# A change to a kernel

A Trainium2 kernel in Tile for eight cores. Each change is traced through the code before it is run; then its result is given, and at the end why.

## The inputs

From the reference program:

~~~python
kernel_name = 'mk_adj_preln_d4_adj_128_52b722'
~~~

The reference program's inputs, by name, type and shape, before any split over the cores:

~~~text
x: bfloat16 [3327, 128]
adj: bfloat16 [3327, 3327]
L0_gnn_Wq: bfloat16 [1024, 128]
L0_gnn_Wk: bfloat16 [1024, 128]
L0_gnn_Wv: bfloat16 [1024, 128]
L0_gnn_Wo: bfloat16 [128, 1024]
L1_gnn_embed: bfloat16 [128, 128]
L1_gnn_layer: bfloat16 [256, 128]
L1_gnn_embed_bias: bfloat16 [128]
L1_gnn_layer_bias: bfloat16 [128]
L2_gnn_weight: bfloat16 [128, 128]
L2_gnn_bias: bfloat16 [128]
L3_gnn_W_in: bfloat16 [128, 128]
L3_gnn_W_out: bfloat16 [128, 128]
~~~

## The kernel

This version passes the check below. Parts that the changes do not touch are left out, as marked.

~~~python
import math
import concourse.bass as bass
from concourse import mybir
from concourse.masks import make_identity
BF = mybir.dt.bfloat16
FP = mybir.dt.float32
A = mybir.AluOpType
F = mybir.ActivationFunctionType
AX = mybir.AxisListType
N = 3327
NB = 416
MT = 26
RL = 448
HS = 17
BLK = [(512 * i, 512) for i in range(6)] + [(3072, 256)]
GT = RL * 128 + 3328
SCALE = 128 ** -0.5
def input_shard_spec():
    return {}
def kernel(tc, ins, outs):
    nc = tc.nc
    x, adj, out = ins["x"], ins["adj"], outs[0]
    pid = nc.partition_id()
    def pool(name, bufs, **kw):
        cm = tc.tile_pool(name=name, bufs=bufs, **kw)
        return cm, cm.__enter__()
    dram_cm, dram = pool("dram", 1, space=bass.MemoryType.DRAM)
    const_cm, const = pool("const", 1)
    psS_cm, psS = pool("psS", 2, space=bass.MemoryType.PSUM)
    psA_cm, psA = pool("psA", 1, space=bass.MemoryType.PSUM)
    accs = [psA.tile([128, 512], FP, name=f"acc{i}") for i in range(2)]
    par = [0]
    qpl, kpl = (dram.tile([8, GT], BF, name=n) for n in ("qpl", "kpl"))
    vfl = dram.tile([GT * 8], BF, name="vfl")
    opl = dram.tile([9, 53376], FP, name="opl")
    edr = [dram.tile([8, 128, MT * w // 8], BF, name=f"edr{b}") for b, (_, w) in enumerate(BLK)]
    def S3(dt=FP):
        if dt == FP:
            return psS.tile([128, 3, 512], FP, name="S")
        return psS.tile([128, 3, 1024], BF, name="S")
    def aux(dt=FP):
        t = accs[1 - par[0]]
        return t[:] if dt == FP else t[:].bitcast(BF)
# ... lines 44 to 48 left out
    ident = const.tile([128, 128], BF, name="ident")
    WoT = const.tile([128, 8, 128], BF, name="WoT")
    xo = const.tile([104, 4, 128], BF, name="xo")
    x1 = const.tile([104, 4, 128], FP, name="x1")
    mhalf = const.tile([128, 4], FP, name="mhalf")
    att_cm, att = pool("att", 1)
    V_sb = att.tile([128, HS, MT, 9], BF, name="V_sb")
    kq_cm, kq = pool("kq", 2)
    eb_cm, ebp = pool("eb", 2)
    pb_cm, pb = pool("pb", 3)
    ob_cm, obp = pool("ob", 2)
    esh_cm, esp = pool("eshare", 1)
    an52, mine = {}, {}
    def eprep_load(b, eng=nc.sync):
        n0, w = BLK[b]
        r = w // 8
        an = esp.tile([64, 3328], BF, name="an52")
        nc.vector.memset(an[:r, 3327:3328], -30000.0)
        r0 = pid * r + n0
        if b < len(BLK) - 1:
            eng.dma_start(out=an[:r, :N], in_=adj[bass.ds(r0, r), :])
        else:
            eng.dma_start(out=an[:r - 1, :N], in_=adj[bass.ds(r0, r - 1), :])
            eng.dma_start(out=an[r - 1:r, :N], in_=adj[bass.ds(nc.s_assert_within(r0 + r - 1 - is7, 0, N - 1), 1), :])
        an52[b] = an
    def eprep_half(b, k):
        r = BLK[b][1] // 8
        st = {}
        def tr(i0, i1):
            if i0 == 0:
                st["ps"] = aux(BF)
                if k == 0:
                    mine[b] = esp.tile([128, MT, r], BF, name="mine")
            av = an52[b][:].rearrange("n (p t) -> n t p", t=MT)
            for i in range(i0, i1):
                nc.tensor.transpose(st["ps"][:, r * i:r * i + r], av[:r, 13 * k + i, :], ident[:r, :r])
        def ex():
            nc.scalar.activation(mine[b][:, 13 * k:13 * k + 13, :].rearrange("p t n -> p (t n)"), st["ps"][:, :13 * r], F.Exp, scale=2.0)
        return [lambda i=i: tr(i, min(i + 2, 13)) for i in range(0, 13, 2)] + [ex]
    def bcast(parts):
        with tc.collective(replica_groups=[list(range(8))], shared_outs=[p[0] for p in parts], sems=len(parts)) as cc:
            for p, recv in zip(parts, cc.sems):
                inc = cc.remote_dma_broadcast_einops(p[1], p[2], remote_sem=recv, repeat=p[3])
                cc.wait_inc(recv, inc if isinstance(inc, int) else 16, acquire=[p[0]])
    def flat(m):
        return m.rearrange("p t n -> p (t n)")
    def eprep_send(b):
        bcast([(edr[b][:], edr[b][:], flat(mine[b][:]), "R p f -> S R p f")])
    def new_E(b):
        r = BLK[b][1] // 8
        return ebp.tile([128, 8 * MT * 64], BF, name="E")[:, :8 * MT * r].rearrange("p (r t n) -> p r t n", r=8, t=MT)
    def load_E(b):
        E = new_E(b)
        nc.sync.dma_start(out=E.rearrange("p r t n -> p r (t n)"), in_=edr[b][:, :, :].rearrange("r p f -> p r f"))
        return E
    def load_heads(s):
        K = kq.tile([128, 3328], BF, name="K")
        Q = kq.tile([128, 3328], BF, name="Q")
        nc.vector.memset(K[:, 3327:3328], 0.0)
        nc.vector.memset(Q[:, 3327:3328], 0.0)
        Vr = kq.tile([128, 4, MT * 8], BF, name="Vr")
        nc.vector.memset(Vr[96:128, :, 200:208], 0.0)
        o = off0 + 3327 * 4 * s
        for g in range(4):
            nc.sync.dma_start(out=K[32 * g:32 * g + 8, :N], in_=kpl[:, bass.ds(o + 3327 * g, N)])
            nc.sync.dma_start(out=Q[32 * g:32 * g + 8, :N], in_=qpl[:, bass.ds(o + 3327 * g, N)])
        vv = vfl[bass.ds(o * 8, 4 * N * 8)].rearrange("(g f) -> g f", g=4)
        nc.sync.dma_start(out=Vr[:127, :, :], in_=vv[:, :127 * 208].rearrange("g (p f) -> p g f", p=127))
        nc.sync.dma_start(out=Vr[127:128, :, :200], in_=vv[None, :, 127 * 208:])
        nc.vector.tensor_copy(V_sb[:, 4 * s:4 * s + 4, :, 0:8], Vr[:].rearrange("p g (t e) -> p g t e", e=8))
        return K, Q
    with tc.tile_pool(name="pro", bufs=1) as pro, tc.tile_pool(name="pro2", bufs=3) as pro2, tc.tile_pool(name="pro3", bufs=6) as pro3:
        xr = pro.tile([112, 4, 128], BF, name="xr")
# ... lines 122 to 124 left out
        for wname in ("L0_gnn_Wk", "L0_gnn_Wq", "L0_gnn_Wv"):
            wn[wname] = pro2.tile([128, 8, 128], BF, name="wn")
# ... lines 127 to 129 left out
        z = pro.tile([128, 208], BF, name="z")
# ... lines 131 to 135 left out
        ps = S3(BF)
        for wi, wname in enumerate(("L0_gnn_Wk", "L0_gnn_Wq", "L0_gnn_Wv")):
            wt = pro.tile([128, 1024], BF, name=wname + "T")
# ... lines 139 to 145 left out
        hT = pro.tile([128, 4, 112], BF, name="hT")
        ps = aux(BF)
# ... lines 148 to 150 left out
        par[0] = 1
        for fn in eprep_half(0, 0):
            fn()
        E = new_E(0)
        m0 = mine[0]
        def store_nat(wi, a, nat):
            if wi < 2:
                dst = (kpl, qpl)[wi]
                nc.sync.dma_start(out=dst[:, 112 * a * 128:112 * (a + 1) * 128].rearrange("h (r w) -> r h w", w=128), in_=nat[:].rearrange("p (h w) -> p h w", h=8))
            else:
                nc.sync.dma_start(out=vfl[112 * a * 1024:112 * (a + 1) * 1024].rearrange("(r f) -> r f", f=1024), in_=nat[:])
        WN = ("L0_gnn_Wk", "L0_gnn_Wq", "L0_gnn_Wv")
        def project(a):
            for wi, wname in enumerate(WN):
                ps = S3()
                for hf in range(2):
                    nc.tensor.matmul(ps[:112, hf, :], hT[:, a, :], wT[wname][:, 512 * hf:512 * hf + 512], start=True, stop=True)
                nat = pro3.tile([112, 1024], BF, name="nat")
                if (3 * a + wi) % 2:
                    nc.vector.tensor_copy(nat[:].rearrange("p (b f) -> p b f", b=2), ps[:112, 0:2, :])
                else:
                    nc.scalar.copy(nat[:].rearrange("p (b f) -> p b f", b=2), ps[:112, 0:2, :])
                store_nat(wi, a, nat)
        project(0)
        project(1)
        par[0] = 0
        for fn in eprep_half(0, 1):
            fn()
        bcast([(E[:, :, 0:13, :], E[:, :, 0:13, :].rearrange("p r t n -> p r (t n)"), flat(m0[:, 0:13, :]), "R p f -> S p R f"),
               (E[:, :, 13:26, :], E[:, :, 13:26, :].rearrange("p r t n -> p r (t n)"), flat(m0[:, 13:26, :]), "R p f -> S p R f")])
        nc.gpsimd.memset(V_sb[:, :, :, 8:9], 1.0)
        KQ = load_heads(0)
        natq = {}
        def project_steps(a):
            steps = []
            for wi, wname in enumerate(WN):
                for hf in range(2):
                    def mm(wi=wi, wname=wname, hf=hf):
                        p = aux()
                        if hf == 0:
                            natq[wi] = pro3.tile([112, 1024], BF, name="nat")
                        nc.tensor.matmul(p[:112, :], hT[:, a, :], wT[wname][:, 512 * hf:512 * hf + 512], start=True, stop=True)
                        nc.vector.tensor_copy(natq[wi][:, 512 * hf:512 * hf + 512], p[:112, :])
                        if hf == 1:
                            store_nat(wi, a, natq[wi])
                    steps.append([mm, lambda: None])
            return steps
        def zero_tails():
            for dst in (qpl, kpl):
                nc.sync.dma_start(out=dst[:, RL * 128:].rearrange("h (p f) -> p h f", p=16), in_=z[:16, None, :].broadcast_to([16, 8, 208]))
            nc.sync.dma_start(out=vfl[RL * 1024:].rearrange("(p f) -> p f", p=128), in_=z[:])
        queue = []
        step_state = {"cur": [], "E": None, "KQ": None}
        def run_fill(left):
            cur = step_state["cur"]
            if not cur and queue:
                batch = queue[0]
                if callable(batch):
                    queue.pop(0)
                    batch()
                    return
                if len(batch) <= left:
                    queue.pop(0)
                    cur = step_state["cur"] = list(batch)
            if cur:
                cur.pop(0)()
        def attn(s, b, KQ, E):
            n0, w = BLK[b]
            r = w // 8
            acc = accs[par[0]]
            Kv = KQ[0][:].rearrange("e (p t) -> e t p", t=MT)
            Q = KQ[1]
            tw_ = 512 // w
            units = [(tp, h) for tp in range(MT // tw_) for h in range(4)]
            G = (len(units) + 2) // 3
            for gi in range(G):
                if gi >= 1:
                    run_fill(G - 1 - gi)
                grp = units[3 * gi:3 * gi + 3]
                L = len(grp)
                S = S3()
                for k, (tp, h) in enumerate(grp):
                    for j in range(tw_):
                        nc.tensor.matmul(S[:, k, w * j:w * j + w], Kv[32 * h:32 * h + 8, tw_ * tp + j, :], Q[32 * h:32 * h + 8, n0:n0 + w], start=True, stop=True)
                Pg = pb.tile([128, 3, 512], BF, name="Pg")
                nc.scalar.activation(Pg[:, :L, :], S[:, :L, :], F.Exp, scale=SCALE)
                Pm = pb.tile([128, 3, 512], BF, name="Pm")
                a = 0
                while a < L:
                    tp = grp[a][0]
                    e = a
                    while e < L and grp[e][0] == tp:
                        e += 1
                    for j in range(tw_):
                        nc.vector.tensor_tensor(
                            Pm[:, a:e, w * j:w * j + w].rearrange("p k (r n) -> p k r n", n=r), Pg[:, a:e, w * j:w * j + w].rearrange("p k (r n) -> p k r n", n=r),
                            E[:, None, :, tw_ * tp + j, :].broadcast_to([128, e - a, 8, r]), A.mult)
                    a = e
                for j in range(tw_):
                    for k, (tp, h) in enumerate(grp):
                        t = tw_ * tp + j
                        nc.tensor.matmul(acc[32 * h:32 * h + 9, :w], V_sb[:, 4 * s + h, t, :], Pm[:, k, w * j:w * j + w], start=(t == 0), stop=(t == MT - 1), tile_position=(0, 32 * h))
            ob = obp.tile([128, 512], FP, name="ob")
            nc.vector.tensor_copy(ob[:, :w], acc[:, :w])
            nn = min(w, N - n0)
            for g in range(4):
                o = 3327 * (4 * s + g) + n0
                nc.sync.dma_start(out=opl[:, o:o + nn], in_=ob[32 * g:32 * g + 9, :nn])
            par[0] ^= 1
        nblk = len(BLK)
        E1 = {}
        def send_direct(b):
            E1[b] = new_E(b)
            d = E1[b].rearrange("p r t n -> p r (t n)")
            bcast([(E1[b], d, flat(mine[b][:]), "R p f -> S p R f")])
        def store_E(b, E):
            nc.sync.dma_start(out=edr[b][:, :, :].rearrange("r p f -> p r f"), in_=E.rearrange("p r t n -> p r (t n)"))
        for b in range(nblk):
            queue.clear()
            if b == 0:
                queue += [lambda: eprep_load(1), lambda: None] + [eprep_half(1, 0), eprep_half(1, 1), lambda: send_direct(1), lambda: eprep_load(2)]
            if b == 1:
                queue += [lambda E=Eprev: store_E(0, E), eprep_half(2, 0), eprep_half(2, 1), lambda: eprep_send(2), lambda: eprep_load(3)]
                queue += project_steps(2)
                queue += [zero_tails]
            if b >= 2:
                if b == 2:
                    queue += [lambda E=Eprev: store_E(1, E)]
                if b + 1 < nblk:
                    queue += [eprep_half(b + 1, 0), eprep_half(b + 1, 1), lambda b=b: eprep_send(b + 1)]
                if b + 2 < nblk:
                    queue += [lambda b=b: eprep_load(b + 2)]
                if b == 2:
                    queue += project_steps(3)
                if b == 4:
                    queue += [lambda: step_state.__setitem__("KQ", load_heads(1))]
            Eprev = E
            attn(0, b, KQ, E)
            for q in queue:
                assert callable(q), (b, len(queue))
                q()
            if b == 0:
                E = E1[1]
            elif b + 1 < nblk:
                E = load_E(b + 1)
            else:
                E = load_E(0)
        KQ = step_state["KQ"]
    late_cm, late = pool("late", 1, side="right", reuse_waits="tile")
    adjT = late.tile([104, 32, NB], BF, name="adjT")
    adjc = late.tile([104, 32, NB], BF, name="adjc")
    ans = {}
    def own_rows(a):
        an = late.tile([104, 3328], BF, name="an")
        nc.vector.memset(an[:, 3327:3328], 0.0)
        if a < 3:
            nc.sync.dma_start(out=an[:, :N], in_=adj[bass.ds(pid * 416 + 104 * a, 104), :])
        else:
            nc.sync.dma_start(out=an[:103, :N], in_=adj[bass.ds(pid * 416 + 312, 103), :])
            nc.sync.dma_start(out=an[103:104, :N], in_=adj[bass.ds(lastrow, 1), :])
        ans[a] = an
    def adjT_piece(a, q):
        st = {}
        def tr(i):
            if i == 0:
                st["ps"] = aux(BF)
            nc.tensor.transpose(st["ps"][:104, 104 * i:104 * i + 104], ans[a][:, (q + i) * 104:(q + i) * 104 + 104], ident[:104, :104])
            if i == 7:
                nc.vector.tensor_copy(adjT[:, q:q + 8, 104 * a:104 * a + 104], st["ps"][:104, :832].rearrange("p (q n) -> p q n", q=8))
        return [lambda i=i: tr(i) for i in range(8)]
    def load_adjc():
        nc.gpsimd.memset(adjc[:, 31, :], 0.0)
        fl = ins["adj"][:, :].flatten()
        win = fl[bass.ds(pid * 416, 3326 * N)].rearrange("(m q) -> m q", q=N)
        nc.sync.dma_start(out=adjc[:, 0:31, :], in_=win[0:3224, 0:416].rearrange("(q p) n -> p q n", p=104))
        nc.sync.dma_start(out=adjc[:102, 31, :], in_=win[3224:3326, 0:416])
        nc.sync.dma_start(out=adjc[102:103, 31, 0:415], in_=fl[bass.ds(pid * 416 + 3326 * N, 415)][None, :])
    def load_wo():
        wo = late.tile([128, 128, 8], BF, name="wo", tag="wopx")
        nc.sync.dma_start(out=wo[:], in_=ins["L0_gnn_Wo"][:, :].rearrange("o (w h) -> o w h", h=8))
        for a in range(3):
            nc.sync.dma_start(out=xo[:, a, :], in_=x[bass.ds(pid * 416 + 104 * a, 104), :])
        nc.sync.dma_start(out=xo[:103, 3, :], in_=x[bass.ds(pid * 416 + 312, 103), :])
        nc.sync.dma_start(out=xo[103:104, 3, :], in_=x[bass.ds(lastrow, 1), :])
        wobox[0] = wo
    wobox = [None]
    def wo_steps():
        st = {}
        def tr(h):
            if h == 0:
                st["ps"] = aux(BF)
            nc.tensor.transpose(st["ps"][:, h * 128:h * 128 + 128], wobox[0][:, :, h], ident[:])
            if h == 7:
                nc.vector.tensor_copy(WoT[:].rearrange("p h w -> p (h w)"), st["ps"])
        return [lambda h=h: tr(h) for h in range(8)]
    lost = {}
    def l0_read(a):
        on = late.tile([104, 9, 128], FP, name="on")
        nc.sync.dma_start(out=on[:], in_=opl[:, bass.ds(pid * 16 + 104 * a * 128, 104 * 128)].rearrange("h (p w) -> p h w", w=128))
        rden = late.tile([104, 128], FP, name="rden")
        nc.vector.reciprocal(rden[:], on[:, 8, :])
        nn = late.tile([104, 8, 128], BF, name="nn")
        nc.vector.tensor_tensor(nn[:], on[:, 0:8, :], rden[:, None, :].broadcast_to([104, 8, 128]), A.mult)
        lost[a] = nn
    def l0_steps(a):
        st = {}
        def tr(h):
            if h == 0:
                st["ps"] = aux(BF)
            nc.tensor.transpose(st["ps"][:, 104 * h:104 * h + 104], lost[a][:, h, :], ident[:104, :104])
            if h == 7:
                st["OT"] = late.tile([128, 8, 104], BF, name="OT")
                nc.vector.tensor_copy(st["OT"][:].rearrange("p h r -> p (h r)"), st["ps"][:, :832])
        def mm(h):
            if h == 0:
                st["ps"] = aux()
            nc.tensor.matmul(st["ps"][:104, :128], st["OT"][:, h, :], WoT[:, h, :], start=(h == 0), stop=(h == 7))
            if h == 7:
                nc.vector.tensor_tensor(x1[:, a, :], xo[:, a, :], st["ps"][:104, :128], A.add)
        return [lambda h=h: tr(h) for h in range(8)] + [lambda h=h: mm(h) for h in range(8)]
    K4b = {}
    def load_extra():
        o = off0 + 3327 * 16
        K4 = late.tile([104, 3328], BF, name="an")
        nc.vector.memset(K4[:8, 3327:3328], 0.0)
        Q4 = late.tile([8, 128], BF, name="Q4")
        nc.sync.dma_start(out=K4[:8, :N], in_=kpl[:, bass.ds(o, N)])
        nc.sync.dma_start(out=Q4[:], in_=qpl[:, bass.ds(o, 128)])
        Vr = kq.tile([128, 4, MT * 8], BF, name="Vr")
        nc.sync.dma_start(out=Vr[:, 0, :], in_=vfl[bass.ds(o * 8, 3328 * 8)].rearrange("(p f) -> p f", p=128))
        nc.vector.tensor_copy(V_sb[:, 16, :, 0:8], Vr[:, 0, :].rearrange("p (t e) -> p t e", e=8))
        K4b[0] = (K4, Q4)
    def attn_extra(E):
        K4, Q4 = K4b[0]
        acc = accs[par[0]]
        Kv = K4[:8, :].rearrange("e (p t) -> e t p", t=MT)
        for t0 in range(0, MT, 12):
            nt = min(12, MT - t0)
            S = S3()
            Sf = S[:].rearrange("p b (u n) -> p (b u) n", n=128)
            for i in range(nt):
                nc.tensor.matmul(Sf[:, i, :], Kv[:, t0 + i, :], Q4[:, :], start=True, stop=True)
            Px = late.tile([128, 12, 128], BF, name="Px", tag="wopx")
            nc.scalar.activation(Px[:, :nt, :], Sf[:, :nt, :], F.Exp, scale=SCALE)
            for r in range(2):
                nc.vector.tensor_tensor(Px[:, :nt, 64 * r:64 * r + 64], Px[:, :nt, 64 * r:64 * r + 64], E[:, r, t0:t0 + nt, :], A.mult)
            for i in range(nt):
                t = t0 + i
                nc.tensor.matmul(acc[0:9, :128], V_sb[:, 16, t, :], Px[:, i, :], start=(t == 0), stop=(t == MT - 1), tile_position=(0, 0))
        ob = obp.tile([128, 512], FP, name="ob")
        nc.vector.tensor_copy(ob[0:32, :128], acc[0:32, :128])
        nc.sync.dma_start(out=opl[:, 53232:53360], in_=ob[0:9, :128])
        par[0] ^= 1
    tw = Tail(tc, ins, const)
    todo = [load_wo, wo_steps()]
    for a in range(4):
        todo += [lambda a=a: own_rows(a)] + [adjT_piece(a, 8 * q) for q in range(4)]
    todo += [load_adjc, load_extra, lambda: tw.weights(aux, ident, mhalf)]
    for s in range(1, 4):
        for b in range(nblk):
            queue.clear()
            Enext = {}
            last = s == 3 and b == nblk - 1
            if b == 1:
                queue.append(lambda s=s: l0_read(s - 1))
            if b == 2:
                queue.append(l0_steps(s - 1))
            if b == 3 and s < 3:
                queue.append(lambda s=s: step_state.__setitem__("KQ", load_heads(s + 1)))
            room = 34 if BLK[b][1] == 512 else 16
            used = sum(1 if callable(q) else len(q) for q in queue)
            while todo:
                c = 1 if callable(todo[0]) else len(todo[0])
                if used + c > room - 2 or (s == 1 and b == 0 and used + c > 10):
                    break
                queue.append(todo.pop(0))
                used += c
            if not last:
                Enext = load_E((b + 1) % nblk)
            attn(s, b, KQ, E)
            assert not queue and not step_state["cur"], (s, b, queue)
            if s == 3 and b == 0:
                attn_extra(E)
            if not last:
                E = Enext
        if s < 3:
            KQ = step_state["KQ"]
    assert not todo
    l0_read(3)
    for fn in l0_steps(3):
        fn()
    for cm in (esh_cm, ob_cm, pb_cm, eb_cm, kq_cm, att_cm):
        cm.__exit__(None, None, None)
    tw.run(out, S3, accs, ident, mhalf, x1, adjT, adjc)
    for cm in (late_cm, psA_cm, psS_cm, const_cm, dram_cm):
        cm.__exit__(None, None, None)
def layernorm_relu(nc, pool, xin, P, tag, mhalf):
    st = pool.tile([P, 4, 6], FP, name=tag + "st")
    ag = pool.tile([P, 4, 2], FP, name=tag + "ag")
# ... lines 450 to 453 left out
    ve = pool.tile([P, 4], FP, name=tag + "ve")
    nc.vector.tensor_scalar(ve[:], ag[:, :, 1], 1e-5, None, A.add)
    rstd = pool.tile([P, 4], FP, name=tag + "rstd")
    nc.gpsimd.tensor_tensor(rstd[:], ve[:], mhalf[:P, :], A.pow)
    y = pool.tile([P, 4, 128], FP, name=tag + "y")
    for a in range(4):
        nc.vector.tensor_scalar(y[:, a, :], xin[:, a, :], ag[:, a, 0:1], rstd[:, a:a + 1], A.subtract, A.mult)
    h = pool.tile([P, 4, 128], BF, name=tag + "h")
    nc.vector.tensor_scalar(h[:], y[:], 0.0, None, A.max)
    return h
class Tail:
    P = 104
    MAXT = 1.0 - 1e-6
    AT = 1.0 - 1e-7
    MN = 1.0 - 0.004
    def __init__(self, tc, ins, const):
        self.tc, self.nc, self.ins, self.const = tc, tc.nc, ins, const
        self.pool = const
        self.uid = 0
    def sm(self):
        self.uid += 1
        return self.pool.tile([self.P, 4], FP, name=f"s_{self.uid}")
    def big(self, n, d=FP):
        self.uid += 1
        return self.pool.tile([self.P, 4, 128], d, name=f"{n}_{self.uid}", tag=f"big_{n}")
    def ts(self, a, s1, s2, o0, o1=None):
        r = self.sm()
        if o1 is None:
            self.nc.vector.tensor_scalar(r[:], a[:], s1, None, o0)
        else:
            self.nc.vector.tensor_scalar(r[:], a[:], s1, s2, o0, o1)
        return r
    def tt(self, a, b, o=A.mult):
        r = self.sm()
        self.nc.vector.tensor_tensor(r[:], a[:], b[:], o)
        return r
    def stt(self, a, s, b, o0, o1):
        r = self.sm()
        self.nc.vector.scalar_tensor_tensor(r[:], a[:], s, b, o0, o1)
        return r
    def rec(self, a):
        r = self.sm()
        self.nc.vector.reciprocal(r[:], a[:])
        return r
    def bc(self, s):
        return s[:, :, None].broadcast_to([self.P, 4, 128])
    def b4(self, b):
        return b[:, None, :].broadcast_to([self.P, 4, 128])
    def y4(self, y):
        return y[:, 0:1].broadcast_to([self.P, 4])
    def rnorm(self, ss, floor):
        c = self.ts(ss, floor, None, A.max)
        r = self.sm()
        self.nc.gpsimd.tensor_tensor(r[:], c[:], self.mh[:self.P, :], A.pow)
        return r, self.tt(c, r)
    def act(self, v, f, **kw):
        r = self.sm()
        self.nc.scalar.activation(r[:], v[:], f, **kw)
        return r
    def preload(self, f, after):
        d = self.sm()
        self.nc.scalar.activation(d[:, 0:1], after[:, 0:1], f, bias=1.0, scale=0.0)
    def artanh2(self, v, hi):
        c = self.ts(v, hi, None, A.min)
        p = self.act(c, F.Ln, bias=1.0, scale=1.0)
        m = self.act(c, F.Ln, bias=1.0, scale=-1.0)
        return self.tt(p, m, A.subtract)
    def sumsq(self, a):
        r = self.sm()
        w = self.big("sqw")
        for i in range(4):
            self.nc.scalar.activation(w[:, i, :], a[:, i, :], F.Square, accum_out=r[:, i:i + 1])
        return r
    def dotb(self, a, b):
        w = self.big("dotw")
        self.nc.vector.tensor_tensor(w[:], a, self.b4(b), A.mult)
        r = self.sm()
        self.nc.vector.tensor_reduce(r[:], w[:], axis=AX.X, op=A.add)
        return r
    def mobius(self, ss, db, g, y2, eps, mul):
        t = self.stt(g, 2.0, db[:], A.mult, A.mult)
        x2 = self.tt(self.tt(g, g), ss)
        cA = self.stt(t, 1.0, self.y4(y2), A.add, A.add)
        d = self.stt(x2, y2[:, 0:1], t[:], A.mult, A.add)
        rd = self.rec(self.ts(d, 1.0, eps, A.add, A.max))
        cB = self.ts(x2, -1.0, 1.0, A.mult, A.add)
        gm = g if mul is None else self.tt(g, mul)
        return self.tt(self.tt(cA, gm), rd), self.tt(cB, rd)
    def lincomb(self, dst, o, c1, b, c2, plus=None):
        t2 = self.big("lc2")
        self.nc.vector.tensor_tensor(t2[:], self.b4(b), self.bc(c2), A.mult)
        if plus is not None:
            self.nc.vector.tensor_tensor(t2[:], t2[:], plus, A.add)
        for a in range(4):
            self.nc.vector.scalar_tensor_tensor(dst[:, a, :], o[:, a, :], c1[:, a:a + 1], t2[:, a, :], A.mult, A.add)
    def weights(self, aux, ident, mhalf):
        nc, const, P = self.nc, self.const, self.P
        self.mh = mhalf
        self.pool = const
        def load_w(name, rows):
            t = const.tile([128, rows // 128, 128], BF, name=name + "sb")
            nc.sync.dma_start(out=t[:], in_=self.ins[name][:, :].rearrange("(a p) d -> p a d", p=128))
            return t
        self.emb = load_w("L1_gnn_embed", 128)
        self.lay = load_w("L1_gnn_layer", 256)
        self.w3i = load_w("L3_gnn_W_in", 128)
        self.w3o = load_w("L3_gnn_W_out", 128)
        w2n = load_w("L2_gnn_weight", 128)
        self.w2T = const.tile([128, 128], BF, name="w2T")
        ps = aux(BF)
        nc.tensor.transpose(ps[:, 0:128], w2n[:, 0, :], ident[:])
        nc.vector.tensor_copy(self.w2T[:], ps[:, 0:128])
        def bias_row(name):
            b16 = const.tile([P, 128], BF, name=name + "b16")
            nc.sync.dma_start(out=b16[:], in_=self.ins[name][None, :].broadcast_to([P, 128]))
            b = const.tile([P, 128], FP, name=name + "b")
            nc.vector.tensor_copy(b[:], b16[:])
            return b, self.sq_row(b, name)
        self.be, self.be2 = bias_row("L1_gnn_embed_bias")
        self.bl, self.bl2 = bias_row("L1_gnn_layer_bias")
        b2, b22 = bias_row("L2_gnn_bias")
        b22p = self.sm()
        nc.vector.tensor_copy(b22p[:], self.y4(b22))
        r, n = self.rnorm(b22p, 1e-30)
        bs = self.tt(self.ts(self.act(n, F.Tanh), self.MN, None, A.min), r)
        self.hb = const.tile([P, 128], FP, name="hb")
        nc.vector.tensor_scalar(self.hb[:], b2[:], bs[:, 0:1], None, A.mult)
        self.hb2 = self.sq_row(self.hb, "hb")
    def sq_row(self, b, name):
        w = self.const.tile([self.P, 128], FP, name=name + "w")
        self.nc.vector.tensor_tensor(w[:], b[:], b[:], A.mult)
        y2 = self.const.tile([self.P, 1], FP, name=name + "y2")
        self.nc.vector.tensor_reduce(y2[:], w[:], axis=AX.X, op=A.add)
        return y2
    def run(self, out, S3, accs, ident, mhalf, x1, adjT, adjc):
        with self.tc.tile_pool(name="tail", bufs=1, reuse_waits="tile") as tp:
            self.pool = tp
            self.run_(out, S3, accs, ident, mhalf, x1, adjT, adjc, tp)
    def run_(self, out, S3, accs, ident, mhalf, x1, adjT, adjc, tp):
        nc, tc, P = self.nc, self.tc, self.P
        tt, ts, stt, rec, bc = self.tt, self.ts, self.stt, self.rec, self.bc
        def psum4():
            return S3()[:P, 0, :].rearrange("p (a d) -> p a d", a=4)
        def transpose4(src, name):
            ps = accs[0][:].bitcast(BF)
            for a in range(4):
                nc.tensor.transpose(ps[:, 104 * a:104 * a + 104], src[:, a, :], ident[:P, :P])
            t = tp.tile([128, 4, 104], BF, name=name)
            nc.vector.tensor_copy(t[:].rearrange("p a r -> p (a r)"), ps[:, 0:416])
            return t
        def gather(mine, name):
            every = tp.tile([P, 8, 512], BF, name="every" + name)
            with tc.collective(replica_groups=[list(range(8))], shared_outs=[every[:]], sems=1) as cc:
                (recv,) = cc.sems
                cc.remote_dma_broadcast_einops(every[:], mine[:].rearrange("p a d -> p (a d)"), remote_sem=recv, repeat="R p f -> S p R f")
                cc.wait_inc(recv, 16, acquire=[every[:]])
            return every
        def adj_mul(every, lhs):
            o = psum4()
            for a in range(4):
                for q in range(32):
                    nc.tensor.matmul(o[:, a, :], lhs[:, q, 104 * a:104 * a + 104], every[:, q // 4, (q % 4) * 128:(q % 4) * 128 + 128], start=(q == 0), stop=(q == 31))
            return o
        def hyper_out(o, mul2, half, b, y2, eps):
            ssr = self.sumsq(o)
            dbr = self.dotb(o, b)
            mul = ts(mul2, half, None, A.mult)
            ss = tt(tt(mul, mul), ssr)
            db = tt(mul, dbr)
            r, n = self.rnorm(ss, 1e-14)
            th = self.act(n, F.Tanh)
            self.preload(F.Ln, th)
            g = tt(th, r)
            return self.mobius(ss, db, g, y2, eps, mul)
# ... lines 628 to 633 left out
        r0, n0 = self.rnorm(ss0, 1e-14)
# ... lines 635 to 645 left out
        ones = tp.tile([104, 1], BF, name="ones")
# ... lines 647 to 676 left out
        x2 = tp.tile([P, 4, 128], FP, name="x2")
# ... lines 678 to 714 left out
        x3 = tp.tile([P, 4, 128], FP, name="x3")
# ... lines 716 to 720 left out
        for i, (lhs, w, rd) in enumerate(((adjT, self.w3i, res[0]), (adjc, self.w3o, res[1]))):
# ... lines 722 to 724 left out
            uT = tp.tile([128, NB], BF, name=f"uT{i}")
# ... lines 726 to 729 left out
            xn_ = tp.tile([P, 4, 128], FP if i == 0 else BF, name=f"xf{i}")
# ... lines 731 to 739 left out
~~~

## The check

Each version is built for the chip and then run in the instruction-level simulator with its race detector on. The run must end, and the outputs must be finite and agree with the reference within bounds. A version can fail by a data race, a semaphore race, a deadlock, NaN or inf, wrong values, a read of memory that it has not written, or a refusal by the build. The simulator fills memory that was never written with NaN and refuses most reads of bytes that still belong to an earlier tile. Tile gives a tile its slot at its first write; tiles of one tag take their slots in the order in which the code first writes them, while other ready work may be reordered; a deadlock over slots is found when the kernel is built. The race detector takes semaphore waits and drains, with what follows from them, as order. Queue order serves between TensorE's matmuls and transposes, except in the row-tile case below; on another engine it does not order a compute instruction's write after an earlier compute instruction's read, whatever the distance. It also counts as data races, when nothing orders them, two engines on one PSUM bank and 32-partition quadrant, reads included; two matmuls from different row tiles of one tiling mode into one bank and quadrant; and two Pool instructions in which different Q7 cores both read or both write the same 16 partitions, the cores being counted from each operand's start partition. A wait on an engine's compute instruction covers its earlier compute instructions. Most reads of SBUF or PSUM bytes last written under another tensor's name are refused, padding included.

## Change 1, to the kernel above

~~~diff
--- before.py
+++ after.py
@@ -193,109 +193,166 @@
                         nc.vector.tensor_copy(natq[wi][:, 512 * hf:512 * hf + 512], p[:112, :])
                         if hf == 1:
                             store_nat(wi, a, natq[wi])
-                    steps.append([mm, lambda: None])
+                    steps.append([mm, lambda: None, lambda: None])
             return steps
         def zero_tails():
             for dst in (qpl, kpl):
                 nc.sync.dma_start(out=dst[:, RL * 128:].rearrange("h (p f) -> p h f", p=16), in_=z[:16, None, :].broadcast_to([16, 8, 208]))
             nc.sync.dma_start(out=vfl[RL * 1024:].rearrange("(p f) -> p f", p=128), in_=z[:])
-        queue = []
-        step_state = {"cur": [], "E": None, "KQ": None}
-        def run_fill(left):
-            cur = step_state["cur"]
-            if not cur and queue:
-                batch = queue[0]
-                if callable(batch):
-                    queue.pop(0)
-                    batch()
-                    return
-                if len(batch) <= left:
-                    queue.pop(0)
-                    cur = step_state["cur"] = list(batch)
-            if cur:
-                cur.pop(0)()
-        def attn(s, b, KQ, E):
+        nblk = len(BLK)
+        blocks = [(s, b) for s in range(4) for b in range(nblk)]
+        blocks.insert(blocks.index((3, 0)) + 1, "extra")
+        cur = {"E": {}, "KQ": {}, "fill": [], "batch": []}
+        def put_ob(rows, w, stores):
+            ob = obp.tile([128, 512], FP, name="ob")
+            nc.vector.tensor_copy(ob[:rows, :w], accs[par[0]][:rows, :w])
+            for dst, src in stores:
+                nc.sync.dma_start(out=dst, in_=ob[src])
+        def block_groups(k):
+            s, b = blocks[k]
             n0, w = BLK[b]
             r = w // 8
-            acc = accs[par[0]]
-            Kv = KQ[0][:].rearrange("e (p t) -> e t p", t=MT)
-            Q = KQ[1]
+            acc = accs[k % 2]
             tw_ = 512 // w
             units = [(tp, h) for tp in range(MT // tw_) for h in range(4)]
             G = (len(units) + 2) // 3
-            for gi in range(G):
-                if gi >= 1:
-                    run_fill(G - 1 - gi)
+            def make(gi):
                 grp = units[3 * gi:3 * gi + 3]
                 L = len(grp)
-                S = S3()
-                for k, (tp, h) in enumerate(grp):
+                g = {}
+                def qk():
+                    K, Q = cur["KQ"][s]
+                    Kv = K[:].rearrange("e (p t) -> e t p", t=MT)
+                    S = g["S"] = S3()
                     for j in range(tw_):
-                        nc.tensor.matmul(S[:, k, w * j:w * j + w], Kv[32 * h:32 * h + 8, tw_ * tp + j, :], Q[32 * h:32 * h + 8, n0:n0 + w], start=True, stop=True)
-                Pg = pb.tile([128, 3, 512], BF, name="Pg")
-                nc.scalar.activation(Pg[:, :L, :], S[:, :L, :], F.Exp, scale=SCALE)
-                Pm = pb.tile([128, 3, 512], BF, name="Pm")
-                a = 0
-                while a < L:
-                    tp = grp[a][0]
-                    e = a
-                    while e < L and grp[e][0] == tp:
-                        e += 1
+                        for i, (tp, h) in enumerate(grp):
+                            nc.tensor.matmul(S[:, i, w * j:w * j + w], Kv[32 * h:32 * h + 8, tw_ * tp + j, :], Q[32 * h:32 * h + 8, n0:n0 + w], start=True, stop=True)
+                def soft():
+                    E = cur["E"][k]
+                    Pg = pb.tile([128, 3, 512], BF, name="Pg")
+                    nc.scalar.activation(Pg[:, :L, :], g["S"][:, :L, :], F.Exp, scale=SCALE)
+                    Pm = g["P"] = pb.tile([128, 3, 512], BF, name="Pm")
+                    a = 0
+                    while a < L:
+                        tp = grp[a][0]
+                        e = a
+                        while e < L and grp[e][0] == tp:
+                            e += 1
+                        for j in range(tw_):
+                            nc.vector.tensor_tensor(
+                                Pm[:, a:e, w * j:w * j + w].rearrange("p k (r n) -> p k r n", n=r), Pg[:, a:e, w * j:w * j + w].rearrange("p k (r n) -> p k r n", n=r),
+                                E[:, None, :, tw_ * tp + j, :].broadcast_to([128, e - a, 8, r]), A.mult)
+                        a = e
+                def pv():
                     for j in range(tw_):
-                        nc.vector.tensor_tensor(
-                            Pm[:, a:e, w * j:w * j + w].rearrange("p k (r n) -> p k r n", n=r), Pg[:, a:e, w * j:w * j + w].rearrange("p k (r n) -> p k r n", n=r),
-                            E[:, None, :, tw_ * tp + j, :].broadcast_to([128, e - a, 8, r]), A.mult)
-                    a = e
-                for j in range(tw_):
-                    for k, (tp, h) in enumerate(grp):
-                        t = tw_ * tp + j
-                        nc.tensor.matmul(acc[32 * h:32 * h + 9, :w], V_sb[:, 4 * s + h, t, :], Pm[:, k, w * j:w * j + w], start=(t == 0), stop=(t == MT - 1), tile_position=(0, 32 * h))
-            ob = obp.tile([128, 512], FP, name="ob")
-            nc.vector.tensor_copy(ob[:, :w], acc[:, :w])
-            nn = min(w, N - n0)
-            for g in range(4):
-                o = 3327 * (4 * s + g) + n0
-                nc.sync.dma_start(out=opl[:, o:o + nn], in_=ob[32 * g:32 * g + 9, :nn])
-            par[0] ^= 1
-        nblk = len(BLK)
-        E1 = {}
+                        for i, (tp, h) in enumerate(grp):
+                            t = tw_ * tp + j
+                            nc.tensor.matmul(acc[32 * h:32 * h + 9, :w], V_sb[:, 4 * s + h, t, :], g["P"][:, i, w * j:w * j + w], start=(t == 0), stop=(t == MT - 1), tile_position=(0, 32 * h))
+                    if gi == G - 1:
+                        nn = min(w, N - n0)
+                        put_ob(128, w, [(opl[:, 3327 * (4 * s + h) + n0:3327 * (4 * s + h) + n0 + nn], (slice(32 * h, 32 * h + 9), slice(0, nn))) for h in range(4)])
+                return dict(qk=qk, soft=soft, pv=pv, k=k, left=G - 1 - gi, first=gi == 0)
+            return [make(gi) for gi in range(G)]
+        def extra_groups(k):
+            acc = accs[k % 2]
+            def make(t0, nt):
+                g = {}
+                def qk():
+                    K4, Q4 = K4b[0]
+                    Kv = K4[:8, :].rearrange("e (p t) -> e t p", t=MT)
+                    g["S"] = S3()[:].rearrange("p b (u n) -> p (b u) n", n=128)
+                    for i in range(nt):
+                        nc.tensor.matmul(g["S"][:, i, :], Kv[:, t0 + i, :], Q4[:, :], start=True, stop=True)
+                def soft():
+                    E = cur["E"][k - 1]
+                    Pg = pb.tile([128, 12, 128], BF, name="Pg")
+                    nc.scalar.activation(Pg[:, :nt, :], g["S"][:, :nt, :], F.Exp, scale=SCALE)
+                    Pm = g["P"] = pb.tile([128, 12, 128], BF, name="Pm")
+                    for r in range(2):
+                        nc.vector.tensor_tensor(Pm[:, :nt, 64 * r:64 * r + 64], Pg[:, :nt, 64 * r:64 * r + 64], E[:, r, t0:t0 + nt, :], A.mult)
+                def pv():
+                    for i in range(nt):
+                        nc.tensor.matmul(acc[0:9, :128], V_sb[:, 16, t0 + i, :], g["P"][:, i, :], start=(t0 + i == 0), stop=(t0 + i == MT - 1), tile_position=(0, 0))
+                    if t0 + nt == MT:
+                        put_ob(32, 128, [(opl[:, 53232:53360], (slice(0, 9), slice(0, 128)))])
+                return dict(qk=qk, soft=soft, pv=pv, k=k, left=0, first=t0 == 0)
+            return [make(0, 12), make(12, 12), make(24, 2)]
+        K4b = {}
+        def run_fill(left):
+            batch = cur["batch"]
+            if not batch and cur["fill"]:
+                if callable(cur["fill"][0]):
+                    cur["fill"].pop(0)()
+                    return
+                if len(cur["fill"][0]) <= left:
+                    batch = cur["batch"] = list(cur["fill"].pop(0))
+            if batch:
+                batch.pop(0)()
+        def begin_block(k):
+            if k + 1 < len(blocks) and k + 1 not in cur["E"]:
+                nxt = k + 2 if blocks[k + 1] == "extra" else k + 1
+                if blocks[k] == "extra":
+                    return
+                cur["E"][nxt] = load_E(blocks[nxt][1])
+        pend = []
+        def run_blocks(ks, fills, drain):
+            def do_pv():
+                g = pend.pop(0)
+                par[0] = g["k"] % 2
+                if g["first"]:
+                    assert not cur["batch"], g["k"]
+                    cur["fill"] += fills(g["k"])
+                g["pv"]()
+                run_fill(g["left"])
+            for k in ks:
+                groups = extra_groups(k) if blocks[k] == "extra" else block_groups(k)
+                begin_block(k)
+                for g in groups:
+                    g["qk"]()
+                    g["soft"]()
+                    pend.append(g)
+                    if len(pend) > 3:
+                        do_pv()
+            if drain:
+                while pend:
+                    do_pv()
+        NOP = [lambda: None]
+        def store_E(b):
+            nc.sync.dma_start(out=edr[b][:, :, :].rearrange("r p f -> p r f"), in_=cur["E"][b].rearrange("p r t n -> p r (t n)"))
         def send_direct(b):
-            E1[b] = new_E(b)
-            d = E1[b].rearrange("p r t n -> p r (t n)")
-            bcast([(E1[b], d, flat(mine[b][:]), "R p f -> S p R f")])
-        def store_E(b, E):
-            nc.sync.dma_start(out=edr[b][:, :, :].rearrange("r p f -> p r f"), in_=E.rearrange("p r t n -> p r (t n)"))
-        for b in range(nblk):
-            queue.clear()
-            if b == 0:
-                queue += [lambda: eprep_load(1), lambda: None] + [eprep_half(1, 0), eprep_half(1, 1), lambda: send_direct(1), lambda: eprep_load(2)]
-            if b == 1:
-                queue += [lambda E=Eprev: store_E(0, E), eprep_half(2, 0), eprep_half(2, 1), lambda: eprep_send(2), lambda: eprep_load(3)]
-                queue += project_steps(2)
-                queue += [zero_tails]
-            if b >= 2:
-                if b == 2:
-                    queue += [lambda E=Eprev: store_E(1, E)]
-                if b + 1 < nblk:
-                    queue += [eprep_half(b + 1, 0), eprep_half(b + 1, 1), lambda b=b: eprep_send(b + 1)]
-                if b + 2 < nblk:
-                    queue += [lambda b=b: eprep_load(b + 2)]
-                if b == 2:
-                    queue += project_steps(3)
-                if b == 4:
-                    queue += [lambda: step_state.__setitem__("KQ", load_heads(1))]
-            Eprev = E
-            attn(0, b, KQ, E)
-            for q in queue:
-                assert callable(q), (b, len(queue))
-                q()
-            if b == 0:
-                E = E1[1]
-            elif b + 1 < nblk:
-                E = load_E(b + 1)
-            else:
-                E = load_E(0)
-        KQ = step_state["KQ"]
+            E = cur["E"][b]
+            bcast([(E, E.rearrange("p r t n -> p r (t n)"), flat(mine[b][:]), "R p f -> S p R f")])
+        cur["E"][0] = E
+        cur["E"][1] = new_E(1)
+        cur["KQ"][0] = KQ
+        def epr(b):
+            return [eprep_half(b, 0) + NOP * 2, eprep_half(b, 1) + NOP]
+        p2, p3 = project_steps(2), project_steps(3)
+        def fills0(k):
+            if k == 0:
+                return [lambda: eprep_load(1)] + NOP * 3 + epr(1) + [lambda: send_direct(1), lambda: eprep_load(2)]
+            if k == 1:
+                return [lambda: store_E(0)] + epr(2) + [lambda: eprep_send(2), lambda: eprep_load(3)] + p2[:3]
+            f = []
+            if k == 2:
+                f += [lambda: store_E(1)]
+            if k + 1 < nblk:
+                f += epr(k + 1) + [lambda: eprep_send(k + 1)]
+            if k + 2 < nblk:
+                f += [lambda: eprep_load(k + 2)]
+            if k == 2:
+                f += p2[3:]
+            if k == 3:
+                f += p3[:3]
+            if k == 4:
+                f += p3[3:] + [zero_tails]
+            if k == 5:
+                f += [lambda: cur["KQ"].__setitem__(1, load_heads(1))]
+            return f
+        sched_cm = tc.manual_schedule(engines={mybir.EngineType.PE})
+        sched_cm.__enter__()
+        run_blocks(range(nblk), fills0, False)
+        assert not cur["batch"] and not any(isinstance(f, list) for f in cur["fill"]), cur["fill"]
     late_cm, late = pool("late", 1, side="right", reuse_waits="tile")
     adjT = late.tile([104, 32, NB], BF, name="adjT")
     adjc = late.tile([104, 32, NB], BF, name="adjc")
@@ -326,7 +383,7 @@
         nc.sync.dma_start(out=adjc[:102, 31, :], in_=win[3224:3326, 0:416])
         nc.sync.dma_start(out=adjc[102:103, 31, 0:415], in_=fl[bass.ds(pid * 416 + 3326 * N, 415)][None, :])
     def load_wo():
-        wo = late.tile([128, 128, 8], BF, name="wo", tag="wopx")
+        wo = late.tile([128, 128, 8], BF, name="wo", tag="wo")
         nc.sync.dma_start(out=wo[:], in_=ins["L0_gnn_Wo"][:, :].rearrange("o (w h) -> o w h", h=8))
         for a in range(3):
             nc.sync.dma_start(out=xo[:, a, :], in_=x[bass.ds(pid * 416 + 104 * a, 104), :])
@@ -368,7 +425,6 @@
             if h == 7:
                 nc.vector.tensor_tensor(x1[:, a, :], xo[:, a, :], st["ps"][:104, :128], A.add)
         return [lambda h=h: tr(h) for h in range(8)] + [lambda h=h: mm(h) for h in range(8)]
-    K4b = {}
     def load_extra():
         o = off0 + 3327 * 16
         K4 = late.tile([104, 3328], BF, name="an")
@@ -380,62 +436,33 @@
         nc.sync.dma_start(out=Vr[:, 0, :], in_=vfl[bass.ds(o * 8, 3328 * 8)].rearrange("(p f) -> p f", p=128))
         nc.vector.tensor_copy(V_sb[:, 16, :, 0:8], Vr[:, 0, :].rearrange("p (t e) -> p t e", e=8))
         K4b[0] = (K4, Q4)
-    def attn_extra(E):
-        K4, Q4 = K4b[0]
-        acc = accs[par[0]]
-        Kv = K4[:8, :].rearrange("e (p t) -> e t p", t=MT)
-        for t0 in range(0, MT, 12):
-            nt = min(12, MT - t0)
-            S = S3()
-            Sf = S[:].rearrange("p b (u n) -> p (b u) n", n=128)
-            for i in range(nt):
-                nc.tensor.matmul(Sf[:, i, :], Kv[:, t0 + i, :], Q4[:, :], start=True, stop=True)
-            Px = late.tile([128, 12, 128], BF, name="Px", tag="wopx")
-            nc.scalar.activation(Px[:, :nt, :], Sf[:, :nt, :], F.Exp, scale=SCALE)
-            for r in range(2):
-                nc.vector.tensor_tensor(Px[:, :nt, 64 * r:64 * r + 64], Px[:, :nt, 64 * r:64 * r + 64], E[:, r, t0:t0 + nt, :], A.mult)
-            for i in range(nt):
-                t = t0 + i
-                nc.tensor.matmul(acc[0:9, :128], V_sb[:, 16, t, :], Px[:, i, :], start=(t == 0), stop=(t == MT - 1), tile_position=(0, 0))
-        ob = obp.tile([128, 512], FP, name="ob")
-        nc.vector.tensor_copy(ob[0:32, :128], acc[0:32, :128])
-        nc.sync.dma_start(out=opl[:, 53232:53360], in_=ob[0:9, :128])
-        par[0] ^= 1
     tw = Tail(tc, ins, const)
-    todo = [load_wo, wo_steps()]
+    todo = [load_wo] + NOP * 4 + [wo_steps() + NOP * 2]
     for a in range(4):
-        todo += [lambda a=a: own_rows(a)] + [adjT_piece(a, 8 * q) for q in range(4)]
-    todo += [load_adjc, load_extra, lambda: tw.weights(aux, ident, mhalf)]
-    for s in range(1, 4):
-        for b in range(nblk):
-            queue.clear()
-            Enext = {}
-            last = s == 3 and b == nblk - 1
-            if b == 1:
-                queue.append(lambda s=s: l0_read(s - 1))
-            if b == 2:
-                queue.append(l0_steps(s - 1))
-            if b == 3 and s < 3:
-                queue.append(lambda s=s: step_state.__setitem__("KQ", load_heads(s + 1)))
-            room = 34 if BLK[b][1] == 512 else 16
-            used = sum(1 if callable(q) else len(q) for q in queue)
-            while todo:
-                c = 1 if callable(todo[0]) else len(todo[0])
-                if used + c > room - 2 or (s == 1 and b == 0 and used + c > 10):
-                    break
-                queue.append(todo.pop(0))
-                used += c
-            if not last:
-                Enext = load_E((b + 1) % nblk)
-            attn(s, b, KQ, E)
-            assert not queue and not step_state["cur"], (s, b, queue)
-            if s == 3 and b == 0:
-                attn_extra(E)
-            if not last:
-                E = Enext
-        if s < 3:
-            KQ = step_state["KQ"]
-    assert not todo
+        todo += [lambda a=a: own_rows(a)] + NOP * 4 + [adjT_piece(a, 8 * q) + NOP * 2 for q in range(4)]
+    todo += [load_adjc, load_extra, tw.load_weights] + NOP * 4 + [[lambda: tw.weights(aux, ident, mhalf)] + NOP * 2]
+    def fills1(k):
+        if blocks[k] == "extra":
+            return []
+        s, b = blocks[k]
+        f = []
+        if b == 1:
+            f += [lambda: l0_read(s - 1)] + NOP * 5
+        if b == 2:
+            f += [l0_steps(s - 1) + NOP]
+        if b == 3 and s < 3:
+            f += [lambda: cur["KQ"].__setitem__(s + 1, load_heads(s + 1))]
+        room = (34 if BLK[b][1] == 512 else 16) - sum(1 if callable(q) else len(q) for q in f) - 1
+        while todo:
+            c = 1 if callable(todo[0]) else len(todo[0])
+            if c > room:
+                break
+            f.append(todo.pop(0))
+            room -= c
+        return f
+    run_blocks(range(nblk, len(blocks)), fills1, True)
+    sched_cm.__exit__(None, None, None)
+    assert not todo and not cur["fill"] and not cur["batch"]
     l0_read(3)
     for fn in l0_steps(3):
         fn()
@@ -546,10 +573,8 @@
             self.nc.vector.tensor_tensor(t2[:], t2[:], plus, A.add)
         for a in range(4):
             self.nc.vector.scalar_tensor_tensor(dst[:, a, :], o[:, a, :], c1[:, a:a + 1], t2[:, a, :], A.mult, A.add)
-    def weights(self, aux, ident, mhalf):
+    def load_weights(self):
         nc, const, P = self.nc, self.const, self.P
-        self.mh = mhalf
-        self.pool = const
         def load_w(name, rows):
             t = const.tile([128, rows // 128, 128], BF, name=name + "sb")
             nc.sync.dma_start(out=t[:], in_=self.ins[name][:, :].rearrange("(a p) d -> p a d", p=128))
@@ -558,16 +583,22 @@
         self.lay = load_w("L1_gnn_layer", 256)
         self.w3i = load_w("L3_gnn_W_in", 128)
         self.w3o = load_w("L3_gnn_W_out", 128)
-        w2n = load_w("L2_gnn_weight", 128)
+        self.w2n = load_w("L2_gnn_weight", 128)
+        self.b16 = {}
+        for name in ("L1_gnn_embed_bias", "L1_gnn_layer_bias", "L2_gnn_bias"):
+            self.b16[name] = const.tile([P, 128], BF, name=name + "b16")
+            nc.sync.dma_start(out=self.b16[name][:], in_=self.ins[name][None, :].broadcast_to([P, 128]))
+    def weights(self, aux, ident, mhalf):
+        nc, const, P = self.nc, self.const, self.P
+        self.mh = mhalf
+        self.pool = const
         self.w2T = const.tile([128, 128], BF, name="w2T")
         ps = aux(BF)
-        nc.tensor.transpose(ps[:, 0:128], w2n[:, 0, :], ident[:])
+        nc.tensor.transpose(ps[:, 0:128], self.w2n[:, 0, :], ident[:])
         nc.vector.tensor_copy(self.w2T[:], ps[:, 0:128])
         def bias_row(name):
-            b16 = const.tile([P, 128], BF, name=name + "b16")
-            nc.sync.dma_start(out=b16[:], in_=self.ins[name][None, :].broadcast_to([P, 128]))
             b = const.tile([P, 128], FP, name=name + "b")
-            nc.vector.tensor_copy(b[:], b16[:])
+            nc.vector.tensor_copy(b[:], self.b16[name][:])
             return b, self.sq_row(b, name)
         self.be, self.be2 = bias_row("L1_gnn_embed_bias")
         self.bl, self.bl2 = bias_row("L1_gnn_layer_bias")
~~~

### Trace

1. Hunks in order.
 - `project_steps`: each list grows from two to three entries (aux bank, `nat` tag).
 - `attn` and its loop become `block_groups`/`extra_groups` with `qk`, `soft`, `pv`, and `run_blocks` delays `pv` by three groups. Touched: S (2 slots of 3 banks), Pg/Pm (`pb`, 3 each), accs, E (`ebp`, 2 slots), K/Q (`kq`, 2 slots), `ob`.
 - `send_direct`, `store_E`, `fills0`, `epr` are rewritten, `cur["E"][1] = new_E(1)` is called early, and `tc.manual_schedule` covers PE.
 - `wo` gets its own tag; Px moves from `late` to `pb`.
 - `attn_extra` goes and `fills1` replaces the queue loop.
 - `Tail.weights` is split into `load_weights` and `weights`.

2. Block and group counts. For w=512, tw_=1, units=104, G=35. For w=256, tw_=2, units=52, G=18. `left` runs 34..0 or 17..0, and `run_fill` is called once per `pv`, so a block has 35 or 18 fill calls.

3. Which acc do the fills use? `par[0] = g["k"] % 2` makes `aux` return `accs[1 - k%2]`. Block k accumulates in `accs[k%2]`, so aux is the other bank, which block k-1 used. Block k-1's last `pv` runs `put_ob` before block k's first `pv`, and the fill comes after that `pv`. A batch must end within its block: when it starts at `left`, `len <= left` holds, and it uses the current call plus later ones, so it ends with at least one call spare. The assert at `first` agrees.

4. Fills for k=0: 1 + 3 NOPs = 4 calls; `eprep_half` has 7 transpose calls + 1 ex = 8, plus 2 = 10, then 8+1 = 9. Total 23, then send and load make 25 ≤ 35. k=1: store 1, 10, 9, send 1, load 1 = 22, and three project batches of 3 = 9, giving 31 ≤ 35. A last batch starts on call 29 (left 6), so it fits. k=2: 1+19+1+1+9 = 31. k=3: 19+1+1+9 = 30. k=4: 19 + eprep_send 1 (k+1=5<6) + no load + 9 + zero_tails 1 = 30. k=5: 1. `p2` has 3·2 = 6 steps, split 3 and 3.

5. `natq` across blocks: `p2[:3]` is wi0 hf0, hf1, wi1 hf0; `p2[3:]` begins wi1 hf1. `natq[1]` persists by dictionary. `nat` has 6 slots, and p3 and p2 do not overlap. The pool `pro3` is still open in k=1..4, since `run_blocks(range(nblk), ...)` stands inside the `with`. But that call has drain False: three groups of block 5 stay pending, and their `pv` and fills run after the `with` closes. Block 5's fill `load_heads(1)` fires at its first `pv`, thus inside. Nothing of pro is touched later.

6. When is `cur["KQ"][1]` set? Block 5 has 18 groups; its first `pv` comes at its 4th `qk`, and runs the only fill. Block 6's `qk` follows. Set in time. For s=1, `load_heads(2)` is a fill at b=3, before block (2,0). `kq` has two slots of K: `load_heads(2)` reuses s=0's slot, whose reads ended at block 5's `qk`s. `load_heads(3)` at (2,3) reuses s=1's slot, whose last `qk` was (1,5). Good.

7. Does `load_heads(1)` read q/k/v after they are all written? zero_tails is issued at k=4, project(3) at k=3 and k=4: before k=5 in code. Head offset for s=1 is `off0 + 13308`; Tile tracks the DRAM deps. Vr has 2 slots, fine. K4 reuses the `an` tag; `an` in `late` has one buffer: own_rows(0..3) then load_extra, in order with adjT_piece batches before.

8. E slots, the danger. `ebp` tag E has two slots. Write order must match slot use. E0 is written in bcast; E1 is written by `send_direct(1)` during block 0's fills. `new_E(1)` only makes the tile; the slot comes at first write. `begin_block(0)`: 1 is in `cur["E"]`, so nothing. Block 1 `begin_block(1)`: `cur["E"][2] = load_E(2)` is traced when block 1 starts, before the last three `pv` of block 0, and before the first `fills0(1)`.

9. Who still reads E0 after `load_E(2)` is traced? E2 takes E0's slot, so E0's readers must be traced before, or the release must wait on them. `soft` of block 0 reads E0 and all are done. But `store_E(0)` is a fill of k=1, traced after `begin_block(1)`, and reads `cur["E"][0]`. Release of a tile depends on all accessors, the later store included. So E2's load waits for `store_E(0)`, a DMA with no dependency on E2: no cycle by itself, as order within SP's queue is the scheduler's to choose.

10. A more serious question: `load_E(2)` reads `edr[2]`, traced at the start of block 1. Who writes `edr[2]`? `eprep_send(2)`, a fill of k=1, traced after. In the earlier loop `E = load_E(b + 1)` came after `attn(0, b, ...)` and its fills. Is this closed by a line? `begin_block(k)` runs before the groups of k; with `nxt = k + 1` it calls `load_E(blocks[nxt][1])` immediately. For k=1: `load_E(2)`, `edr[2]` unwritten. `fills(1)` is only appended at block 1's first `do_pv`, which follows three more `qk`s.

11. Could `load_E` be deferred? It issues `nc.sync.dma_start` at once, with no lambda. Tile derives RAW by trace order; a read traced first becomes a WAR against the later broadcast, so the DMA runs before the broadcast writes `edr[2]`. The same for `edr[3]` at k=2, `edr[4]` at k=3, `edr[5]` at k=4. At k=5, `load_E(0)` reads `edr[0]`, written by `store_E(0)` in k=1: good.

12. Check the index again. k=0: k+1=1 is present, skipped. k=1: `k + 1 = 2` is not in `cur["E"]`, whose keys are 0 and 1. `blocks[2]` is `(0, 2)`, not "extra". So `cur["E"][2] = load_E(2)`. Certain on every core. `edr2` is a fresh `dram.tile` and no printed line before writes it.

13. How does the read appear? `edr[2]` in DRAM was never written, so a tile read before first write. Tile may refuse at build, or the simulator supplies NaN. The printed rule names a read of memory not written. A cycle is also conceivable: the E2 load waits on `store_E(0)`'s release, but that does not wait on E2; `soft` of block 2 comes later. PE order under `manual_schedule` puts block 1's `pv`s and fill transposes before block 2's `qk`, and none needs E2. No cycle through PE.

14. Remaining places. `pb` Pm: three slots but four groups pending before `do_pv`: at the fourth group, `soft` writes a fourth Pm while `pend` holds groups 0..2, and then `pv` of group 0 is traced. Pm of group 3 needs group 0's slot, released after `pv`(0), which is later in PE order than `qk`(3) but does not depend on `soft`(3). `qk`(3) needs the S slot of group 1, freed by its Exp, which needs a Pg slot only. No cycle.

15. Extra block: `begin_block((3,0))` loads for k+2, and `extra` reads `cur["E"][k-1]`. Its successor's load is in slot two; the block after loads into (3,0)'s slot only after the extra's softs. Fits. Pg as [128,12,128] is 1536 elements, as is [128,3,512]; same name, same size. `pv` with tile_position (0,0) and `put_ob(32, ...)` reads rows 0..31, of which its own matmuls filled rows 0..8; rows 9..31 are read likewise in the original. PSUM pre-clear lines are left out.

16. `load_weights` writes `w2n` and `b16` from `const` before `weights`; `mh` is set in `weights`. `wo` [128,128,8] BF is 2 KiB in its own tag, where it was shared with Px of 3 KiB: space does not grow.

17. Ranking: the premature `load_E(2)` of `edr[2]` is met on every schedule, in block 1 of the first head group. Next would be wrong mask values had the memory held data, but the tiles are fresh. The forecast is a read of never-written DRAM bytes, since the only writer, `eprep_send(2)`, is traced later.

Verdict before the run: it reads memory that it has not written, or goes out of bounds (chance of passing: 4 in 100).

### Result

The version produced NaN or inf.

~~~text
concourse.bass_interp.WorkerFailure: Worker process crashed during simulation: 1 (exit code 1), 2 (exit code 1), 3 (exit code 1), 4 (exit code 1), 5 (exit code 1), 6 (exit code 1), 7 (exit code 1), 8 (exit code 1)
Worker 1 raised bass_rust.NonfiniteError: edr2_120 has 1703936 nan elements, 100%
(The other workers' errors are in this exception's `raised`, and on stderr.)
~~~

## Trying a fix

Steps 10 to 12 found it: `edr2_120` is `edr[2]`, whose 8 × 128 × 1664 = 1703936 elements are all NaN when `load_E(2)` reads them. The loads of blocks 2 to 5 must follow their `eprep_send` in code, so they become fills behind it.

~~~diff
--- before.py
+++ after.py
@@ -290,5 +290,5 @@
                 batch.pop(0)()
         def begin_block(k):
-            if k + 1 < len(blocks) and k + 1 not in cur["E"]:
+            if k >= nblk - 1 and k + 1 < len(blocks) and k + 1 not in cur["E"]:
                 nxt = k + 2 if blocks[k + 1] == "extra" else k + 1
                 if blocks[k] == "extra":
@@ -329,9 +329,11 @@
             return [eprep_half(b, 0) + NOP * 2, eprep_half(b, 1) + NOP]
         p2, p3 = project_steps(2), project_steps(3)
+        def fetch_E(b):
+            cur["E"][b] = load_E(b)
         def fills0(k):
             if k == 0:
                 return [lambda: eprep_load(1)] + NOP * 3 + epr(1) + [lambda: send_direct(1), lambda: eprep_load(2)]
             if k == 1:
-                return [lambda: store_E(0)] + epr(2) + [lambda: eprep_send(2), lambda: eprep_load(3)] + p2[:3]
+                return [lambda: store_E(0)] + epr(2) + [lambda: eprep_send(2), lambda: eprep_load(3), lambda: fetch_E(2)] + p2[:3]
             f = []
             if k == 2:
@@ -341,4 +343,6 @@
             if k + 2 < nblk:
                 f += [lambda: eprep_load(k + 2)]
+            if k + 1 < nblk:
+                f += [lambda: fetch_E(k + 1)]
             if k == 2:
                 f += p2[3:]
~~~

Each fetch is fill call 21 to 23 of its block, behind the send and within the 32 calls that precede the next block's first `soft`. Both `store_E` calls now precede the reuse of their slots, and `begin_block(5)` still loads `edr[0]`. Blocks 1 to 5 hold at most 32 fill calls of 35. The risk left is a fault hidden behind the NaN, such as slots under the fixed TensorE order or the left-out lines. Chance of passing: 80 in 100.

The patched version passed the check.

The check confirms the new load order, but the patched version was not run on a chip. The patch cures the fault and gives up only the start-of-block prefetch of blocks 2 to 6. "The loads of blocks 2 to 5" leaves out block 6, which `k + 1 < nblk` covers. "`begin_block(5)` still loads `edr[0]`" is false: `nblk` is 7, so `begin_block(6)` loads it.

## Why change 1 failed

The rule is from the tools: `cc.wait_inc` holds this core's later reads and writes of the buffers in `acquire=`. A load traced before the collective is not one of them.

The passing kernel before the change called `load_E(b + 1)` after `attn` and the emptied queue, so the send came first.

On a chip this also harms (not run): `E` of block 2 is that early load, `soft` multiplies by it, and no later line reloads it, so the mask would be whatever DRAM held.

The trace in hindsight. The cause was reached; steps 10 to 12 decided it. Step 10 is false in one count: "follows three more `qk`s"; block 1's first `do_pv` on its own group comes after its fourth `qk`, as step 6 has it for block 5. Steps 4, 5, 6 and 11 also count one block too few: `BLK` has seven entries, so `nblk` is 7. Block 5 has 35 groups and block 6 has 18. Before the patch k = 4 has 31 fills and k = 5 has 21, of which `load_heads(1)` is the last, not one that fires at block 5's first `pv`. It is still set before block 7, the first of s = 1; the groups left pending are block 6's, and the last `qk` of s = 1 is in (1, 6). In step 11, the load at k = 5 is `load_E(6)`, one more load traced before its send, and `load_E(0)` comes at k = 6. Step 13 is false where it puts all of block 1's `pv`s before block 2's `qk`: the last three come after block 2's first three `qk`s, since `pend` carries three groups over. It left the report open between a build refusal and NaN; the message settles that the build went through and that the simulation stopped at NaN. The slot doubts of steps 9 and 14 led to no deadlock, and the patched version ran to its end. Step 15 rested in part on left-out PSUM clearing lines.

To carry over. When a prefetch is moved to the start of a block while its producer is a queued fill, trace which call comes first for each index. A load traced before the collective that fills its source does not wait for it.
